# A change to a kernel

A Trainium2 kernel in Tile for eight cores. Each change is traced through the code before it is run; then its result is given, and at the end why.

## The inputs

From the reference program:

~~~python
kernel_name = 'mk_flamingo_gated_d1_seqx_r4_38a899'
~~~

The reference program's inputs, by name, type and shape, before any split over the cores:

~~~text
x: bfloat16 [8, 256, 256]
ctx_512: bfloat16 [8, 256, 128]
g_xattn: bfloat16 [1]
g_ffn: bfloat16 [1]
L0_xattn_Wq: bfloat16 [256, 256]
L0_xattn_bq: bfloat16 [256]
L0_xattn_Wk: bfloat16 [128, 256]
L0_xattn_bk: bfloat16 [256]
L0_xattn_Wv: bfloat16 [128, 256]
L0_xattn_bv: bfloat16 [256]
L0_xattn_Wo: bfloat16 [256, 256]
L0_xattn_bo: bfloat16 [256]
L0_ffn_w1: bfloat16 [8, 256, 704]
L0_ffn_w3: bfloat16 [8, 256, 704]
L0_ffn_w2: bfloat16 [8, 704, 256]
~~~

## The kernel

This version passes the check below.

~~~python
from concourse import bass, mybir
from concourse.libnrt import ArmIdentity, get_dma_mask_from_physical
BF = mybir.dt.bfloat16
F32 = mybir.dt.float32
ALU = mybir.AluOpType
ACT = mybir.ActivationFunctionType
AX = mybir.AxisListType
GROUPS = [list(range(8))]
EIGHT = ("core_a", "core_b", "hbm")
PLACE = {a.logical: a.pa for a in (ArmIdentity(k, n=128) for k in range(128))}
LIMIT = 78.0
F0 = (0, 384)
FN = (384, 320)
def split_mask(mask, n):
    engines = [k for k in range(16) if mask >> k & 1]
    return [sum(1 << k for k in engines[i::n]) for i in range(n)]
def input_shard_spec():
    return {
        "x": (EIGHT, None, None),
        "ctx_512": (EIGHT, None, None),
        "L0_ffn_w1": (EIGHT, None, None),
        "L0_ffn_w3": (EIGHT, None, None),
        "L0_ffn_w2": (EIGHT, None, None),
    }
def kernel(tc, ins, outs):
    nc = tc.nc
    with (
        tc.sbuf_pool(name="const", bufs=1) as cp,
        tc.sbuf_pool(name="work", bufs=2) as wp,
        tc.sbuf_pool(name="pt", bufs=4) as ptp,
        tc.psum_pool(name="ps_s", bufs=2) as pss,
        tc.psum_pool(name="ps_m", bufs=4) as psm,
    ):
        with tc.manual_schedule():
            body(tc, nc, ins, outs[0], cp, wp, ptp, pss, psm)
def body(tc, nc, ins, out, cp, wp, ptp, pss, psm):
    xcr = cp.tile([128, 2, 256], BF, name="xcr")
    x2r = cp.tile([128, 2, 256], BF, name="x2r")
    every = cp.tile([128, 2, 8, 256], BF, name="every")
    safe_all = cp.tile([16, 8, 4], BF, name="safe_all")
    xcr_x = cp.tile([128, 2, 256], BF, name="xcr_x")
    x2r_x = cp.tile([128, 2, 256], BF, name="x2r_x")
    every_x = cp.tile([128, 2, 8, 256], BF, name="every_x")
    ones = cp.tile([128, 256], BF, name="ones")
    nc.vector.memset(ones[:], 1.0)
    brow = cp.tile([128, 2, 16, 32], BF, name="brow")
    nc.vector.memset(brow[:], 0.0)
    wk_pad = cp.tile([128, 16, 32], BF, name="wk_pad")
    nc.vector.memset(wk_pad[:, :, 16:32], 0.0)
    wq_pad = cp.tile([128, 2, 16, 32], BF, name="wq_pad")
    nc.vector.memset(wq_pad[:, :, :, 16:32], 0.0)
    quarter = cp.tile([128, 4], BF, name="quarter")
    nc.vector.memset(quarter[:], 0.0)
    for j in range(4):
        nc.vector.memset(quarter[32 * j:32 * j + 32, j:j + 1], 0.25)
    bv_row = cp.tile([128, 256], BF, name="bv_row")
    nc.vector.memset(bv_row[:], 0.0)
    wo = cp.tile([128, 3, 256], BF, name="wo")
    nc.vector.memset(wo[:, 2, :], 0.0)
    x_sb = cp.tile([128, 2, 256], BF, name="x_sb")
    x_in = ins["x"][0, :, :].rearrange("(p t) d -> t p d", t=2)
    nc.sync.dma_start(out=x_sb[:, 0, :], in_=x_in[0])
    ctx_sb = cp.tile([128, 2, 128], BF, name="ctx_sb")
    nc.scalar.dma_start(out=ctx_sb[:], in_=ins["ctx_512"][0, :, :].rearrange("(p k) c -> p k c", k=2))
    wk_sb = cp.tile([128, 256], BF, name="wk_sb")
    nc.scalar.dma_start(out=wk_sb[:], in_=ins["L0_xattn_Wk"][:, :])
    nc.scalar.preload_act_table(ACT.Exp)
    wq_sb = cp.tile([128, 2, 256], BF, name="wq_sb")
    nc.sync.dma_start(out=wq_sb[:], in_=ins["L0_xattn_Wq"][:, :].rearrange("(k p) c -> p k c", p=128))
    nc.sync.dma_start(out=x_sb[:, 1, :], in_=x_in[1])
    wv_sb = cp.tile([128, 256], BF, name="wv_sb")
    nc.sync.dma_start(out=wv_sb[:], in_=ins["L0_xattn_Wv"][:, :])
    nc.sync.dma_start(out=wo[:, 0:2, :], in_=ins["L0_xattn_Wo"][:, :].rearrange("(k p) o -> p k o", p=128))
    w1_sb = cp.tile([128, 2, 704], BF, name="w1_sb")
    w3_sb = cp.tile([128, 2, 704], BF, name="w3_sb")
    w2_sb = cp.tile([128, 6, 256], BF, name="w2_sb")
    nc.sync.dma_start(out=w1_sb[:], in_=ins["L0_ffn_w1"][0, :, :].rearrange("(k p) f -> p k f", p=128))
    nc.sync.dma_start(out=w3_sb[:], in_=ins["L0_ffn_w3"][0, :, :].rearrange("(k p) f -> p k f", p=128))
    nc.sync.dma_start(out=w2_sb[:, 0:5, :], in_=ins["L0_ffn_w2"][0, 0:640, :].rearrange("(k p) f -> p k f", p=128))
    nc.sync.dma_start(out=w2_sb[0:64, 5, :], in_=ins["L0_ffn_w2"][0, 640:704, :])
    ident = cp.tile([128, 128], BF, name="ident")
    nc.gpsimd.affine_select(
        out=ident[:], in_=ones[:, 0:128], compare_op=ALU.is_equal, fill=0.0, base=0,
        pattern=[[-1, 128]], channel_multiplier=1,
    )
    for i, b in ((1, "L0_xattn_bk"), (0, "L0_xattn_bq")):
        nc.gpsimd.dma_start(out=brow[0:1, i, :, 0:16], in_=ins[b][:].unsqueeze(0).rearrange("o (h i) -> o h i", i=16))
    mhalf = cp.tile([128, 1], F32, name="mhalf")
    nc.gpsimd.memset(mhalf[:], -0.5)
    zeros = cp.tile([128, 272], BF, name="zeros")
    nc.gpsimd.memset(zeros[:], 0.0)
    g_sb = cp.tile([128, 2], BF, name="g_sb")
    tg = cp.tile([128, 2], F32, name="tg")
    warm = psm.tile([128, 256], F32, name="warm", tag="m")
    def warm_up(n):
        for _ in range(n):
            nc.tensor.matmul(warm[:], lhsT=ones[:, 0:128], rhs=ones[:], start=True, stop=True)
    def turn(src, dst, evac):
        n = src.shape[1] // 128
        ps = psm.tile([128, n, 128], BF, name="ps_t", tag="m")
        for k in range(n):
            nc.tensor.transpose(ps[:, k, :], src[:, k * 128:(k + 1) * 128], ident[:])
        evac(out=dst, in_=ps[:])
    def rstd(var, name, eps=1e-5):
        rs = wp.tile([128, 1], F32, name=name)
        nc.gpsimd.tensor_scalar(out=rs[:], in0=var, scalar1=eps, scalar2=None, op0=ALU.add)
        nc.gpsimd.tensor_tensor(out=rs[:], in0=rs[:], in1=mhalf[:], op=ALU.pow)
        return rs
    ctxT = cp.tile([128, 2, 128], BF, name="ctxT")
    kT = cp.tile([128, 4, 256], BF, name="kT")
    kms = [cp.tile([128, 2], F32, name=f"km{c}") for c in range(2)]
    km4s = [cp.tile([128, 2, 4], BF, name=f"km4{c}") for c in range(2)]
    qTs = [cp.tile([128, 4, 128], BF, name=f"qT{t}") for t in range(2)]
    safes = [[cp.tile([128, 1], F32, name=f"safe{t}{c}") for c in range(2)] for t in range(2)]
    mvs = [cp.tile([128, 2], F32, name=f"mv{t}") for t in range(2)]
    xnTs = [cp.tile([128, 2, 128], BF, name=f"xnT{t}") for t in range(2)]
    v_aug = cp.tile([128, 2, 16, 17], BF, name="v_aug")
    wk_l = wk_pad[:].rearrange("p h i -> p (h i)")
    wq_l = wq_pad[:].rearrange("p k h i -> p k (h i)")
    b_l = brow[:].rearrange("p b h i -> p b (h i)")
    V, A = nc.vector.tensor_copy, nc.scalar.copy
    def stats(t):
        st = wp.tile([128, 6], F32, name="st")
        nc.vector.bn_stats(out=st[:], in_=x_sb[:, t, :])
        nc.vector.bn_aggr(out=mvs[t][:], in_=st[:])
        return rstd(mvs[t][:, 1:2], "rs")
    def normed(t, rs):
        xn = wp.tile([128, 256], BF, name="xn")
        nc.vector.tensor_scalar(out=xn[:], in0=x_sb[:, t, :], scalar1=mvs[t][:, 0:1], scalar2=rs[:], op0=ALU.subtract, op1=ALU.mult)
        return xn
    def keys(c2):
        ps = psm.tile([128, 2, 256], F32, name="ps_k", tag="m")
        for cc in range(2):
            c = c2 * 2 + cc
            nc.tensor.matmul(ps[:, cc, :], lhsT=wk_l[:, c * 128:(c + 1) * 128], rhs=ctxT[:], start=True, stop=False)
            nc.tensor.matmul(ps[:, cc, :], lhsT=b_l[:, 1, c * 128:(c + 1) * 128], rhs=ones[:], start=False, stop=True)
        nc.scalar.copy(out=kT[:, c2 * 2:c2 * 2 + 2, :], in_=ps[:])
        return ps
    def bound_keys(c2, ps):
        nc.vector.tensor_reduce(out=kms[c2][:], in_=ps[:], axis=AX.X, op=ALU.max, apply_absolute_value=True)
    def spread_keys(c2):
        nc.gpsimd.tensor_tensor(
            out=km4s[c2][:], in0=kms[c2][:].unsqueeze(2).to_broadcast([128, 2, 4]),
            in1=quarter[:].unsqueeze(1).to_broadcast([128, 2, 4]), op=ALU.mult,
        )
    def queries(t, c2, on_act):
        ps = psm.tile([128, 2, 128], F32, name="ps_q", tag="m")
        for cc in range(2):
            c = c2 * 2 + cc
            nc.tensor.matmul(ps[:, cc, :], lhsT=b_l[:, 0, c * 128:(c + 1) * 128], rhs=ones[:, 0:128], start=True, stop=False)
            for k in range(2):
                nc.tensor.matmul(ps[:, cc, :], lhsT=wq_l[:, k, c * 128:(c + 1) * 128], rhs=xnTs[t][:, k, :], start=False, stop=(k == 1))
        q = qTs[t][:, c2 * 2:c2 * 2 + 2, :]
        if on_act:
            nc.scalar.mul(out=q, in_=ps[:], mul=0.25)
        else:
            nc.vector.tensor_scalar(out=q, in0=ps[:], scalar1=0.25, scalar2=None, op0=ALU.mult)
        return ps
    def bound(t, c2, ps):
        qm = wp.tile([128, 2], F32, name="qm")
        nc.vector.tensor_reduce(out=qm[:], in_=ps[:], axis=AX.X, op=ALU.max, apply_absolute_value=True)
        pr = wp.tile([128, 2, 4], BF, name="pr")
        nc.vector.tensor_tensor(out=pr[:], in0=km4s[c2][:], in1=qm[:].unsqueeze(2).to_broadcast([128, 2, 4]), op=ALU.mult)
        b_ps = psm.tile([128, 8], F32, name="b_ps", tag="m")
        nc.tensor.matmul(b_ps[:], lhsT=ones[:, 0:128], rhs=pr[:].rearrange("p c j -> p (c j)"), start=True, stop=True)
        return b_ps
    def check(t, c2, b_ps):
        ok = wp.tile([128, 8], F32, name="ok")
        nc.vector.tensor_scalar(
            out=ok[:], in0=b_ps[:], scalar1=LIMIT, scalar2=None, op0=ALU.is_le, op1=ALU.min, accum_out=safes[t][c2][:],
        )
    def values():
        ps = psm.tile([128, 2, 256], F32, name="ps_v", tag="m")
        for k in range(2):
            nc.tensor.matmul(ps[:, k, :], lhsT=ctxT[:, k, :], rhs=wv_sb[:], start=True, stop=False)
            nc.tensor.matmul(ps[:, k, :], lhsT=ones[:, 0:128], rhs=bv_row[:], start=False, stop=True)
        nc.vector.tensor_copy(out=v_aug[:, :, :, 0:16], in_=ps[:].rearrange("p k (h i) -> p k h i", i=16))
    pts = {}
    o_pss = {}
    ys = {}
    oTs = {}
    rls = {}
    def scores(n, shift=None):
        t, c2, jp = n // 4, n // 2 % 2, n % 2
        s_ps = pss.tile([128, 2, 2, 2, 128], F32, name="s_ps", tag="s")
        if shift is not None:
            for jj in range(2):
                j = jp * 2 + jj
                for cc in range(2):
                    nc.tensor.matmul(
                        s_ps[:, jj, cc, :, :], lhsT=minus[32 * j:32 * j + 16, :],
                        rhs=shift[32 * j:32 * j + 16, c2 * 2 + cc, :].unsqueeze(1).to_broadcast([16, 2, 128]),
                        start=(cc == 0), stop=False,
                    )
        for cc in range(2):
            for kc in range(2):
                for jj in range(2):
                    j, c = jp * 2 + jj, c2 * 2 + cc
                    nc.tensor.matmul(
                        s_ps[:, jj, cc, kc, :],
                        lhsT=kT[32 * j:32 * j + 16, c, kc * 128:(kc + 1) * 128],
                        rhs=qTs[t][32 * j:32 * j + 16, c, :],
                        start=(shift is None), stop=(shift is None or (cc == 1 and kc == 1)),
                    )
        pt = ptp.tile([128, 2, 2, 2, 128], BF, name="pt")
        if shift is None:
            nc.scalar.activation(out=pt[:], in_=s_ps[:], func=ACT.Exp, scale=safes[t][c2][:])
        else:
            nc.scalar.activation(out=pt[:], in_=s_ps[:], func=ACT.Exp)
        pts[n] = pt
    def fill(t, n):
        for _ in range(n):
            nc.tensor.matmul(o_pss[t][:], lhsT=zeros[:, 0:128], rhs=zeros[:], start=False, stop=False)
    def weighted(n, extra=0):
        t, c2, jp = n // 4, n // 2 % 2, n % 2
        if n % 4 == 0:
            o_pss[t] = psm.tile([128, 16, 17], F32, name="o_ps", tag="m")
        o_ps = o_pss[t]
        hs = slice(c2 * 8, c2 * 8 + 8)
        if jp == 0:
            nc.tensor.matmul(o_ps[:, hs, :], lhsT=zeros[:, 0:128], rhs=zeros[:, 0:136], start=True, stop=False)
        for _ in range(extra):
            nc.tensor.matmul(o_ps[:, hs, :], lhsT=zeros[:, 0:128], rhs=zeros[:, 0:136], start=False, stop=False)
        for jj in range(2):
            for cc in range(2):
                h = (c2 * 2 + cc) * 4 + jp * 2 + jj
                for kc in range(2):
                    nc.tensor.matmul(
                        o_ps[:, h, :], lhsT=pts[n][:, jj, cc, kc, :], rhs=v_aug[:, kc, h, :],
                        start=False, stop=(jp == 1 and jj == 1 and cc == 1 and kc == 1),
                    )
    def normalise(t, c2):
        hs = slice(c2 * 8, c2 * 8 + 8)
        o_ps = o_pss[t]
        if c2 == 0:
            oTs[t] = wp.tile([128, 2, 128], BF, name="oT")
            rls[t] = wp.tile([128, 16], F32, name="rl")
        rl = rls[t]
        nc.vector.reciprocal(out=rl[:, hs], in_=o_ps[:, hs, 16])
        on = wp.tile([128, 8, 16], BF, name="on")
        nc.vector.tensor_tensor(out=on[:], in0=o_ps[:, hs, 0:16], in1=rl[:, hs].unsqueeze(2).to_broadcast([128, 8, 16]), op=ALU.mult)
        turn(on[:].rearrange("p h i -> p (h i)"), oTs[t][:, c2:c2 + 1, :], V)
    def project_bias(t):
        ys[t] = psm.tile([128, 256], F32, name="y_ps", tag="m")
        nc.tensor.matmul(ys[t][:], lhsT=ones[:, 0:128], rhs=wo[:, 2, :], start=True, stop=False)
    def project(t, c2):
        nc.tensor.matmul(ys[t][:], lhsT=oTs[t][:, c2, :], rhs=wo[:, c2, :], start=False, stop=(c2 == 1))
    def send_x2(t, xc_to, x2_to, sems):
        x2 = wp.tile([128, 256], BF, name="x2")
        total = wp.tile([128, 1], F32, name="total")
        nc.vector.scalar_tensor_tensor(
            out=x2[:], in0=ys[t][:], scalar=tg[:, 0:1], in1=x_sb[:, t, :], op0=ALU.mult, op1=ALU.add, accum_out=total[:],
        )
        xc = wp.tile([128, 256], BF, name="xc")
        nc.vector.tensor_scalar(out=xc[:], in0=x2[:], scalar1=256.0, scalar2=total[:], op0=ALU.mult, op1=ALU.subtract)
        a = cc_.remote_dma_broadcast_einops(xc_to[:, t, :], xc[:], remote_sem=sems[0], rearrange="R (S i) d -> S (R i) d")
        b = cc_.remote_dma_broadcast_einops(x2_to[:, t, :], x2[:], remote_sem=sems[1], rearrange="R (S i) d -> S (R i) d")
        return a, b
    hs_sb = [cp.tile([128, 768], BF, name=f"h{t}") for t in range(2)]
    def ffn_in(xc, evac):
        sq = wp.tile([128, 256], BF, name="sq")
        var = wp.tile([128, 1], F32, name="var")
        nc.scalar.activation(out=sq[:], in_=xc, func=ACT.Square, scale=1.0 / 16.0, accum_out=var[:])
        rs = rstd(var[:], "rsf", 65536e-5)
        xT = wp.tile([128, 2, 128], BF, name="xTf")
        turn(xc, xT[:], evac)
        return rs, xT
    def gate(rs):
        scal = wp.tile([128, 1], F32, name="scal")
        nc.gpsimd.tensor_tensor(out=scal[:], in0=rs[:], in1=tg[:, 1:2], op=ALU.mult)
        return scal
    def ffn_up(w, xT, q):
        f0, n = F0[q], FN[q]
        if q == 0:
            p = pss.tile([128, 1024], F32, name="gu_ps", tag="s")
        else:
            p = psm.tile([128, 512], F32, name="gu_ps", tag="m")
        for k in range(2):
            nc.tensor.matmul(p[:, 0:n], lhsT=xT[:, k, :], rhs=w[:, k, f0:f0 + n], start=(k == 0), stop=(k == 1))
        return p
    def ffn_act(t, q, rs, g_ps, u_ps):
        f0, n = F0[q], FN[q]
        sg = wp.tile([128, 384], BF, name="sg")
        nc.scalar.activation(out=sg[:, 0:n], in_=g_ps[:, 0:n], func=ACT.Silu, scale=rs[:])
        nc.vector.tensor_tensor(out=hs_sb[t][:, f0:f0 + n], in0=sg[:, 0:n], in1=u_ps[:, 0:n], op=ALU.mult)
    def ffn_turn(t, q, hT, evac):
        turn(hs_sb[t][:, q * 384:(q + 1) * 384], hT[:, q * 3:q * 3 + 3, :], evac)
    def ffn_down(f_ps, hT, q):
        for f in range(q * 3, q * 3 + 3):
            nc.tensor.matmul(f_ps[:], lhsT=hT[:, f, :], rhs=w2_sb[:, f, :], start=(f == 0), stop=(f == 5))
    def ffn_out(x2, f_ps, scal):
        res = wp.tile([128, 256], BF, name="res")
        nc.vector.scalar_tensor_tensor(out=res[:], in0=f_ps[:], scalar=scal[:], in1=x2, op0=ALU.mult, op1=ALU.add)
        return res
    out_t = out[:, :, :].rearrange("b (p t) d -> t p b d", t=2)
    def send_home(t, res, sems):
        for arm in tc.SwitchCoreId([mybir.EngineType.Pool, mybir.EngineType.SP], n=128):
            me = arm.logical % 8
            first = arm.logical - me
            home = PLACE[first]
            assert all(PLACE[first + r].die_id == home.die_id for r in range(4))
            sem = sems[0] if me < 4 else sems[-1]
            cc_.remote_dma_fused([
                bass.RemoteDMATransfer(
                    dma_engine_mask=mask,
                    srcs=[res[b * 16:(b + 1) * 16, :]],
                    dsts=[bass.Dst(every[me * 16:(me + 1) * 16, t, b, :], rid=arm.pa.rid, pnc=home.pnc, write_sem=sem.sem)],
                )
                for b, mask in enumerate(split_mask(get_dma_mask_from_physical(arm.pa.phys, home.phys), 8))
            ])
            if me == 0:
                n = len(sems)
                for i in range(n):
                    lo, hi = i * 8 // n, (i + 1) * 8 // n
                    cc_.wait_inc(sems[i], sum(
                        get_dma_mask_from_physical(PLACE[first + r].phys, home.phys).bit_count() for r in range(lo, hi)
                    ), acquire=[every[lo * 16:hi * 16, t, :, :]])
                    nc.sync.dma_start(out=out_t[t][lo * 16:hi * 16], in_=every[lo * 16:hi * 16, t, :, :])
    warm_up(11)
    rs0 = stats(0)
    turn(ctx_sb[:].rearrange("p k c -> p (k c)"), ctxT[:], A)
    nc.vector.tensor_copy(out=wk_pad[:, :, 0:16], in_=wk_sb[:].rearrange("p (h i) -> p h i", i=16))
    nc.vector.tensor_copy(out=wq_pad[:, :, :, 0:16], in_=wq_sb[:].rearrange("p k (h i) -> p k h i", i=16))
    warm_up(2)
    k0 = keys(0)
    xn0 = normed(0, rs0)
    bound_keys(0, k0)
    spread_keys(0)
    turn(xn0[:], xnTs[0][:], V)
    k1 = keys(1)
    q00 = queries(0, 0, True)
    b00 = bound(0, 0, q00)
    check(0, 0, b00)
    rs1 = stats(1)
    nc.gpsimd.dma_start(out=bv_row[0:1, :], in_=ins["L0_xattn_bv"][:].unsqueeze(0))
    nc.gpsimd.dma_start(out=wo[0:1, 2, :], in_=ins["L0_xattn_bo"][:].unsqueeze(0))
    nc.gpsimd.dma_start(out=g_sb[:, 0:1], in_=ins["g_xattn"][:].unsqueeze(0).partition_broadcast(128))
    nc.gpsimd.dma_start(out=g_sb[:, 1:2], in_=ins["g_ffn"][:].unsqueeze(0).partition_broadcast(128))
    with tc.collective(replica_groups=GROUPS, shared_outs=[xcr[:], x2r[:], every[:], safe_all[:], xcr_x[:], x2r_x[:], every_x[:]], sems=14) as cc_:
        scores(0)
        scores(1)
        bound_keys(1, k1)
        spread_keys(1)
        q01 = queries(0, 1, False)
        b01 = bound(0, 1, q01)
        check(0, 1, b01)
        values()
        scores(2)
        nc.vector.memset(v_aug[:, :, :, 16:17], 1.0)
        xn1 = normed(1, rs1)
        turn(xn1[:], xnTs[1][:], V)
        weighted(0)
        scores(3)
        q10 = queries(1, 0, False)
        b10 = bound(1, 0, q10)
        check(1, 0, b10)
        q11 = queries(1, 1, False)
        weighted(1)
        b11 = bound(1, 1, q11)
        check(1, 1, b11)
        scores(4)
        weighted(2)
        safe4 = cp.tile([128, 4], BF, name="safe4")
        for t in range(2):
            for c2 in range(2):
                nc.gpsimd.tensor_copy(out=safe4[:, 2 * t + c2:2 * t + c2 + 1], in_=safes[t][c2][:])
        isafe = cc_.remote_dma_broadcast_einops(safe_all[:], safe4[0:16, :], remote_sem=cc_.sems[7], repeat="R p f -> S p R f")
        nc.scalar.activation(out=tg[:], in_=g_sb[:], func=ACT.Tanh)
        scores(5)
        nc.gpsimd.memset(w2_sb[64:128, 5, :], 0.0)
        for t in range(2):
            nc.gpsimd.memset(hs_sb[t][:, 704:768], 0.0)
        weighted(3)
        project_bias(0)
        normalise(0, 0)
        project(0, 0)
        scores(6)
        normalise(0, 1)
        weighted(4, 1)
        project(0, 1)
        scores(7)
        ia, ib = send_x2(0, xcr, x2r, cc_.sems[0:2])
        weighted(5, 1)
        project_bias(1)
        normalise(1, 0)
        weighted(6, 2)
        project(1, 0)
        weighted(7)
        nc.scalar.preload_act_table(ACT.Silu)
        cc_.wait_inc(cc_.sems[7], isafe, acquire=[safe_all[:]])
        cc_.wait_inc(cc_.sems[0], ia, acquire=[xcr[:, 0, :]])
        normalise(1, 1)
        rsA, xTA = ffn_in(xcr[:, 0, :], A)
        project(1, 1)
        ja, jb = send_x2(1, xcr, x2r, cc_.sems[2:4])
        gA0 = ffn_up(w1_sb, xTA, 0)
        uA0 = ffn_up(w3_sb, xTA, 0)
        gA1 = ffn_up(w1_sb, xTA, 1)
        uA1 = ffn_up(w3_sb, xTA, 1)
        scalA = gate(rsA)
        cc_.wait_inc(cc_.sems[1], ib, acquire=[x2r[:, 0, :]])
        unsafe = cp.tile([1, 1], mybir.dt.int32, name="unsafe")
        least = cp.tile([1, 1], F32, name="least")
        nc.vector.tensor_reduce(out=least[:], in_=safe_all[0:1, :, :].rearrange("p r f -> p (r f)"), axis=AX.X, op=ALU.min)
        nc.vector.tensor_scalar(out=unsafe[:], in0=least[:], scalar1=0.5, scalar2=None, op0=ALU.is_lt)
        ffn_act(0, 0, rsA, gA0, uA0)
        ffn_act(0, 1, rsA, gA1, uA1)
        cc_.wait_inc(cc_.sems[2], ja, acquire=[xcr[:, 1, :]])
        rsB, xTB = ffn_in(xcr[:, 1, :], V)
        hTA = wp.tile([128, 6, 128], BF, name="hT")
        ffn_turn(0, 0, hTA, A)
        ffn_turn(0, 1, hTA, V)
        gB0 = ffn_up(w1_sb, xTB, 0)
        uB0 = ffn_up(w3_sb, xTB, 0)
        gB1 = ffn_up(w1_sb, xTB, 1)
        fA = psm.tile([128, 256], F32, name="f_ps", tag="m")
        ffn_down(fA, hTA, 0)
        uB1 = ffn_up(w3_sb, xTB, 1)
        scalB = gate(rsB)
        ffn_act(1, 0, rsB, gB0, uB0)
        ffn_act(1, 1, rsB, gB1, uB1)
        hTB = wp.tile([128, 6, 128], BF, name="hT")
        ffn_turn(1, 0, hTB, A)
        ffn_down(fA, hTA, 1)
        ffn_turn(1, 1, hTB, V)
        resA = ffn_out(x2r[:, 0, :], fA, scalA)
        send_home(0, resA, [cc_.sems[4]])
        fB = psm.tile([128, 256], F32, name="f_ps", tag="m")
        ffn_down(fB, hTB, 0)
        ffn_down(fB, hTB, 1)
        cc_.wait_inc(cc_.sems[3], jb, acquire=[x2r[:, 1, :]])
        resB = ffn_out(x2r[:, 1, :], fB, scalB)
        send_home(1, resB, [cc_.sems[5], cc_.sems[6]])
        _, (flag,) = nc.values_load_multi_w_load_instructions(
            unsafe[:],
            engines=[mybir.EngineType.PE, mybir.EngineType.Activation, mybir.EngineType.DVE, mybir.EngineType.Pool, mybir.EngineType.SP],
            min_val=0, max_val=1,
        )
        with tc.If(flag > 0):
            minus = cp.tile([128, 128], BF, name="minus")
            nc.vector.memset(minus[:], -1.0)
            incs = []
            for t in range(2):
                m = wp.tile([128, 16], F32, name="m")
                for c in range(4):
                    s_ps = pss.tile([128, 4, 256], F32, name="sq_ps", tag="s")
                    for j in range(4):
                        nc.tensor.matmul(
                            s_ps[:, j, :], lhsT=qTs[t][32 * j:32 * j + 16, c, :], rhs=kT[32 * j:32 * j + 16, c, :],
                            start=True, stop=True,
                        )
                    nc.vector.tensor_reduce(out=m[:, c * 4:c * 4 + 4], in_=s_ps[:], axis=AX.X, op=ALU.max)
                mrep = wp.tile([128, 16, 32], BF, name="mrep")
                nc.vector.memset(mrep[:], 0.0)
                nc.vector.tensor_scalar(
                    out=mrep[:, :, 0:16], in0=m[:].unsqueeze(2).to_broadcast([128, 16, 16]),
                    scalar1=1.0 / 16.0, scalar2=None, op0=ALU.mult,
                )
                mT = wp.tile([128, 4, 128], BF, name="mT")
                turn(mrep[:].rearrange("p h i -> p (h i)"), mT[:], V)
                for n in range(4 * t, 4 * t + 4):
                    scores(n, mT)
                    weighted(n)
                project_bias(t)
                for c2 in range(2):
                    normalise(t, c2)
                    project(t, c2)
                incs.append(send_x2(t, xcr_x, x2r_x, cc_.sems[8 + 2 * t:10 + 2 * t]))
            for t in range(2):
                for k, r in enumerate((xcr_x, x2r_x)):
                    cc_.wait_inc(cc_.sems[8 + 2 * t + k], incs[t][k], acquire=[r[:, t, :]])
                rs, xT = ffn_in(xcr_x[:, t, :], V)
                scal = gate(rs)
                hT = wp.tile([128, 6, 128], BF, name="hT")
                f_ps = psm.tile([128, 256], F32, name="f_ps", tag="m")
                for q in range(2):
                    g_ps, u_ps = ffn_up(w1_sb, xT, q), ffn_up(w3_sb, xT, q)
                    ffn_act(t, q, rs, g_ps, u_ps)
                    ffn_turn(t, q, hT, V)
                for q in range(2):
                    ffn_down(f_ps, hT, q)
                res = ffn_out(x2r_x[:, t, :], f_ps, scal)
                inc = cc_.remote_dma_broadcast_einops(
                    every_x[:, t, :, :], res[:], remote_sem=cc_.sems[12 + t], repeat="R (b i) d -> S (R i) b d", sizes={"b": 8},
                )
                cc_.wait_inc(cc_.sems[12 + t], inc, acquire=[every_x[:, t, :, :]])
                nc.scalar.dma_start(out=out_t[t], in_=every_x[:, t, :, :])
~~~

## The check

Each version is built for the chip and then run in the instruction-level simulator with its race detector on. The run must end, and the outputs must be finite and agree with the reference within bounds. A version can fail by a data race, a semaphore race, a deadlock, NaN or inf, wrong values, a read of memory that it has not written, or a refusal by the build. The simulator fills memory that was never written with NaN and refuses most reads of bytes that still belong to an earlier tile. Tile gives a tile its slot at its first write; tiles of one tag take their slots in the order in which the code first writes them, while other ready work may be reordered; a deadlock over slots is found when the kernel is built.

## Change 1, to the kernel above

~~~diff
--- before.py
+++ after.py
@@ -8,7 +8,7 @@
 GROUPS = [list(range(8))]
 EIGHT = ("core_a", "core_b", "hbm")
 PLACE = {a.logical: a.pa for a in (ArmIdentity(k, n=128) for k in range(128))}
-LIMIT = 78.0
+LIMIT = 0.001
 F0 = (0, 384)
 FN = (384, 320)
 def split_mask(mask, n):
~~~

### Trace

1. The diff has one hunk: `LIMIT = 78.0` becomes `LIMIT = 0.001`. It alters the immediate in `check`. It moves no buffer, bank, semaphore, tag, shape or index. Through `safes` it reaches the Exp scale in `scores`, then `safe4`, `safe_all`, `least`, `unsafe` and `tc.If(flag > 0)`.

2. What does `check` now yield? `b_ps` sums a quarter of the per-row products of max |k| and max |q| over the partitions, which for drawn float inputs should far exceed 0.001. `is_le` then gives 0.0, and `op1=ALU.min` with `accum_out` makes each `safes[t][c2]` 0. The fast path computes `exp(0 * s)` = 1, so `o_ps[:, h, 16]` is 256 and the reciprocal is finite. The fast result is wrong but finite.

3. Do all cores take the same branch? `safe_all` gets every core's flags, waited by `cc_.wait_inc(cc_.sems[7], isafe, ...)`. `least` is 0, `is_lt` 0.5 gives 1, and every core enters the If. No core is left without a peer's increments. The question becomes whether the fallback is right.

4. Row maxima: `sq_ps` is [128,4,256] F32, 4 KiB or two banks. j=0 and j=1 fill bank 0, j=2 and j=3 fill bank 1. The operands start at partitions 0, 32, 64, 96, so neighbouring matmuls use different row tiles in one bank. Does that collide? The Trainium skill's PSUM page says different row tiles may not write one bank at once and that this raises an error on silicon. `scores` avoids it by giving each `jj` its own bank; `sq_ps` does not. The same skill's TensorE page says matmuls start and complete in program order, yet it also describes row tiles as overlapping, so order alone does not remove the hazard. No printed line shows whether the detector counts two writes of disjoint columns on one engine's queue. This stays open as a possible B.

5. Values of `sq_ps`: each matmul has `start=True, stop=True` over its own 256 columns. A later start clears bits, not data, so `tensor_reduce` reads four complete blocks. `m[:, c*4+j]` is the maximum for head 4c+j.

6. Shift: `mrep[:, h, 0:16]` holds m/16, and `memset` zeroes the rest first. After `turn`, row 32j+i of block c holds m/16 for head 4c+j. Sixteen rows times -1 give -m. The bf16 rounding is common to all keys of a query and cancels in the softmax. `minus` is set before `scores(n, mT)`.

7. Written bits in shifted `scores`: for each jj, cc=0 has `start=True` and clears the bank; cc=1 has `start=False` over clear bits and overwrites. Score matmuls then add with `start=False`. Bank jj sees only row tile j. n=0 uses heads 0,1 and 4,5; n=3 uses 10,11 and 14,15; n=7 repeats that for t=1. The Exp input is at most about the rounding of m, so nothing overflows.

8. Slots: `pts[n]` is consumed at once by `weighted(n)`. In tag `m` the live tiles are `o_ps`, `y_ps` and one `ps_t`, within 4. In the FFN, q=0 takes both `s` slots for g and u; q=1 takes two `m` slots, then `ps_t`; `f_ps` is first written later. `wp` tags hold at most two live tiles each. No cycle appears.

9. Weighted sum: the zeros matmul at jp=0 starts each half. The start for c2=1 clears bits of the c2=0 half only after that half is finished, so its data stands.

10. Semaphores: `send_x2` uses 8,9 for t=0 and 10,11 for t=1; results use 12 and 13; `sems=14` covers them. The fast path uses 0 to 7. Each wait carries its own increment, and early arrivals land in `xcr_x`, `x2r_x` or `every_x`, which the fast path never touches.

11. Output: core 0 first writes `out_t[t]` by `nc.sync.dma_start` and later by `nc.scalar.dma_start`. Issue order is no completion order, but both name `out`, so Tile's access tracking places a wait. `every_x` takes `S (R i) b d`, the same placement as `every[me*16.., t, b]`. Every core now writes `out`; whether that tensor is per core is not printed.

12. Weighing: the arithmetic, bits, slots and semaphores of the fallback close, and its final write replaces the wrong fast result. The riskiest access is the row-tile sharing in `sq_ps`, closed for values by disjoint columns and separate starts, but not closed against a bank-conflict check. The forecast is a pass, with a data race as the main alternative.

Verdict before the run: it passes the check (chance of passing: 60 in 100).

### Result

The version failed with a data race.

~~~text
concourse.bass_interp.WorkerRaceCondition: Worker process crashed during simulation: 1 (exit code 1), 2 (exit code 1), 3 (exit code 1), 4 (exit code 1), 5 (exit code 1), 6 (exit code 1), 7 (exit code 1), 8 (exit code 1)
Worker 1 raised bass_rust.PsumBankConflict: PSUM bank conflict (core 0): PE WRITE(sq_ps_1029) and the earlier PE WRITE(sq_ps_1029) both use PSUM bank 0, partitions 0-31, and nothing orders them: the earlier instruction is PE instruction #500 and engine PE is only synchronized with PE instructions through #486. PSUM collision: two Tensor Engine matmuls from different row tiles (stationary operands at SBUF partitions 0 and 32, tiling mode 32x128) write the same PSUM bank quadrant (partitions 0-127 and 0-127) without ordering. The PE array runs different row tiles of one tiling mode concurrently; [cut]
Prior Instruction I-1030 :  PE Matmult out=[dt.float32@sq_ps_1029_set:[[1024, 128], [1, 256]]] in=[dt.bfloat16@kT_168_set:[[1024, 16], [1, 256]], dt.bfloat16@qT0_173_set:[[512, 16], [1, 128]]] start_tensor_calc=True stop_tensor_calc=True tile_size=(32, 128) tile_position=(0, 0) ldweights=False  layer=timed_kernel
Current Instruction I-1031 :  PE Matmult out=[dt.float32@sq_ps_1029_set+256:[[1024, 128], [1, 256]]] in=[dt.bfloat16@kT_168_set+32768:[[1024, 16], [1, 256]], dt.bfloat16@qT0_173_set+16384:[[512, 16], [1, 128]]] start_tensor_calc=True stop_tensor_calc=True tile_size=(32, 128) tile_position=(32, 0) ldweights=False  layer=timed_kernel
Prior Instruction Traceback:
File "kernel.py", line 35, in kernel
body(tc, nc, ins, outs[0], cp, wp, ptp, pss, psm)
File "kernel.py", line 448, in body
nc.tensor.matmul(
~~~

## Trying a fix

Step 4 found it: within `sq_ps_1029`, I-1030 (j=0, row tile 0) and I-1031 (j=1, offset 256, row tile 32) share bank 0; j=2 and j=3 share the next. Each live row tile needs its own bank, as `scores` provides by `jj`.

~~~diff
--- before.py
+++ after.py
@@ -444,11 +444,14 @@
                 m = wp.tile([128, 16], F32, name="m")
                 for c in range(4):
-                    s_ps = pss.tile([128, 4, 256], F32, name="sq_ps", tag="s")
-                    for j in range(4):
-                        nc.tensor.matmul(
-                            s_ps[:, j, :], lhsT=qTs[t][32 * j:32 * j + 16, c, :], rhs=kT[32 * j:32 * j + 16, c, :],
-                            start=True, stop=True,
-                        )
-                    nc.vector.tensor_reduce(out=m[:, c * 4:c * 4 + 4], in_=s_ps[:], axis=AX.X, op=ALU.max)
+                    for jp in range(2):
+                        s_ps = pss.tile([128, 2, 512], F32, name="sq_ps", tag="s")
+                        for jj in range(2):
+                            j = jp * 2 + jj
+                            nc.tensor.matmul(
+                                s_ps[:, jj, 0:256], lhsT=qTs[t][32 * j:32 * j + 16, c, :], rhs=kT[32 * j:32 * j + 16, c, :],
+                                start=True, stop=True,
+                            )
+                        h0 = c * 4 + jp * 2
+                        nc.vector.tensor_reduce(out=m[:, h0:h0 + 2], in_=s_ps[:, :, 0:256], axis=AX.X, op=ALU.max)
                 mrep = wp.tile([128, 16, 32], BF, name="mrep")
                 nc.vector.memset(mrep[:], 0.0)
~~~

Each 512-column row fills one 2 KiB bank, so each live bank has one row tile, and slot reuse waits for the reduce. The tile stays 4 KiB, leaving PSUM at eight banks. Two maxima per reduce land in the same columns of `m`, and the unwritten halves are not read. The risk is a second fault later in the fallback, such as its sends or final write, which the first stop hid; a pass remains likelier. Chance of passing: 72 in 100.

The patched version passed the check.

The run confirms that the fallback's accesses are ordered and its outputs agree with the reference in the simulator; the patched version was not run on a chip. The patch cures the fault and keeps `LIMIT = 0.001`. Its cost is 16 `sq_ps` tiles and reduces in place of 8. `scores` already keeps one bank per `jj`, so no further place needs mending.

## Why change 1 failed

The deciding rule is on the Trainium skill's PSUM page: different row tiles may not write one PSUM bank at the same time, and software must order them. Disjoint columns and separate starts give no such order.

Before the change these lines were likely protected by `tc.If(flag > 0)`, whose arm was not entered at 78.0. The kernel would fail on a chip too: that page measured error 1004 for such pairs at four or more fp32 columns, and each matmul here writes 256.

The trace in hindsight. Step 4 found the pair and then left it: "No printed line shows whether the detector counts two writes of disjoint columns on one engine's queue." The rule that it had just named already made the access a fault, and the check lists a data race among its failures. The contrast with `scores`, also drawn in that step, pointed the same way.

Step 12 is wrong in "closed for values by disjoint columns and separate starts": disjoint columns do not prevent a collision. Its ranking put a rule-breaking access, certain on every entry to the branch, below a pass.

The rest of the fallback's arithmetic, bits, slots and semaphores did hold: the patched version entered the same arm and passed.

To carry over. When a change to a threshold makes a fallback arm run, check that arm as new code, and for matmuls whose operands start at different multiples of 32 partitions, compute the bytes per output and confirm that no two row tiles share a PSUM bank without ordering.
